# A change to a kernel

A Trainium2 kernel in Tile for eight cores. Each change is traced through the code before it is run; then its result is given, and at the end why.

## The inputs

From the reference program:

~~~python
kernel_name = 'mk_pixart_seq_d2_seqx_r8_95f3ec'
~~~

The reference program's inputs, by name, type and shape, before any split over the cores:

~~~text
x: bfloat16 [1, 1024, 128]
cond_1024: bfloat16 [1, 128]
ctx_1024: bfloat16 [1, 6404, 128]
L0_xcond_ada_w: bfloat16 [128, 768]
L0_xcond_ada_b: bfloat16 [768]
L0_xcond_qkv_w: bfloat16 [128, 384]
L0_xcond_qkv_b: bfloat16 [384]
L0_xcond_self_o_w: bfloat16 [128, 128]
L0_xcond_self_o_b: bfloat16 [128]
L0_xcond_norm2_g: bfloat16 [128]
L0_xcond_norm2_b: bfloat16 [128]
L0_xcond_q_w: bfloat16 [128, 128]
L0_xcond_q_b: bfloat16 [128]
L0_xcond_kv_w: bfloat16 [128, 256]
L0_xcond_kv_b: bfloat16 [256]
L0_xcond_cross_o_w: bfloat16 [128, 128]
L0_xcond_cross_o_b: bfloat16 [128]
L0_xcond_mlp_w1: bfloat16 [128, 512]
L0_xcond_mlp_b1: bfloat16 [512]
L0_xcond_mlp_w2: bfloat16 [512, 128]
L0_xcond_mlp_b2: bfloat16 [128]
L1_xcond_Wq: bfloat16 [128, 128]
L1_xcond_bq: bfloat16 [128]
L1_xcond_Wkv: bfloat16 [128, 256]
L1_xcond_bkv: bfloat16 [256]
L1_xcond_Wp: bfloat16 [128, 128]
L1_xcond_bp: bfloat16 [128]
L1_xcond_Wss_q: bfloat16 [128, 256]
L1_xcond_bss_q: bfloat16 [256]
L1_xcond_Wss_kv: bfloat16 [128, 256]
L1_xcond_bss_kv: bfloat16 [256]
~~~

## The kernel

This version passes the check below.

~~~python
import math
from contextlib import ExitStack
import numpy as np
import ml_dtypes
import concourse.bass as bass
import concourse.tile as tile
from concourse import mybir
F32 = mybir.dt.float32
BF = mybir.dt.bfloat16
ALU = mybir.AluOpType
ACTF = mybir.ActivationFunctionType
AX = mybir.AxisListType
NS = 2
QW = 512 // NS
T = QW // 128
NB = 51
NK = NB * 128
RAW_SHIFT = 55.0 * math.sqrt(8.0)
LIMIT = 1e30
ESC = 1.0 / math.sqrt(8.0)
GROUPS = [list(range(8))]
def input_shard_spec():
    return {}
def _consts():
    p = np.arange(128)[:, None]
    c = np.arange(128)[None, :]
    ident = (p == c).astype(np.float32)
    o4 = np.arange(4)[None, :]
    o36 = np.arange(36)[None, :]
    bv = ((p // 32 == o36 // 9) & (p % 32 < 4)).astype(np.float32)
    cen = ident - 1.0 / 128
    bd = ((p // 32 == c // 32) & (c % 32 < 4)).astype(np.float32)
    e8 = (p % 32 == 8).astype(np.float32)
    hm = (p // 32 == o4).astype(np.float32)
    return np.concatenate([ident, cen, bd, bv, e8, hm], axis=1)
def kernel(tc, ins, outs):
    with ExitStack() as outer:
        _kernel(tc, ins, outs, outer)
def _kernel(tc, ins, outs, outer):
    nc = tc.nc
    V, A, G, PE, SP = nc.vector, nc.scalar, nc.gpsimd, nc.tensor, nc.sync
    out = outs[0]
    F = outer.enter_context(tc.tile_pool(name="flags", bufs=1))
    cnp = _consts().astype(ml_dtypes.bfloat16)
    cst_d = nc.inline_tensor(cnp, name="cst_tab")
    rm = np.zeros((2, 128, 2), np.float32)
    rm[0, :, 0] = 1.0
    rm[1, :, 1] = 1.0
    rm_d = nc.inline_tensor(rm, name="rmask_tab")
    flag = F.tile([128, 4 * T], F32, name="flag")
    V.memset(flag[:], 0.0)
    bad_i = F.tile([1, 1], mybir.dt.int32, name="bad_i")
    def forward(exact, es):
        K = es.enter_context(tc.tile_pool(name="konst", bufs=1))
        W = es.enter_context(tc.tile_pool(name="work", bufs=2))
        Q4 = es.enter_context(tc.tile_pool(name="q4", bufs=4))
        PP = es.enter_context(tc.tile_pool(name="pp", bufs=8))
        PS = es.enter_context(tc.tile_pool(name="ps_s", bufs=2, space=bass.MemoryType.PSUM))
        PA = es.enter_context(tc.tile_pool(name="ps_a", bufs=2, space=bass.MemoryType.PSUM))
        PM = es.enter_context(tc.tile_pool(name="ps_m", bufs=2, space=bass.MemoryType.PSUM))
        es.enter_context(tc.manual_schedule())
        def misc(shape, dt=F32):
            return PM.tile(shape, dt, tag="misc", name="misc")
        pid = SP.partition_id()
        g = SP.snap(pid // 2)
        r = SP.snap(pid % 2)
        x_all = K.tile([128, 8, 128], BF, name="x_all")
        xr = ins["x"][0, :, :].rearrange("(p t) c -> p t c", t=8)
        SP.dma_start(x_all[:, 0:4, :], xr[:, bass.ds(r * 4, 4), :])
        SP.dma_start(x_all[:, 4:8, :], xr[:, bass.ds(4 - r * 4, 4), :])
        condc = K.tile([128, 1], BF, name="condc")
        A.dma_start(condc[:], ins["cond_1024"][0, :].unsqueeze(1))
        ada_w = K.tile([128, 768], BF, name="ada_w")
        A.dma_start(ada_w[:, 0:256], ins["L0_xcond_ada_w"][:, 0:256])
        cst = K.tile([128, cnp.shape[1]], BF, name="cst")
        A.dma_start(cst[:], cst_d[:, :])
        ident = cst[:, 0:128]
        cen = cst[:, 128:256]
        bd = cst[:, 256:384]
        bv = cst[:, 384:420]
        e8 = cst[:, 420:421]
        hmask = cst[:, 421:425]
        def group_cols(src, nsec, name):
            t = K.tile([128, nsec, 32], BF, name=name)
            SP.dma_start(t[:], src[:, :].rearrange("c (s n) -> c s n", s=nsec)[:, :, bass.ds(g * 32, 32)])
            return t
        rows = {}
        rowbuf = K.tile([128, 2944], BF, name="rowbuf")
        V.memset(rowbuf[:, 0:768], 0.0)
        G.memset(rowbuf[:, 768:2944], 0.0)
        rowpos = [0]
        def row(nm, lo, hi, eng):
            o, n = rowpos[0], hi - lo
            rowpos[0] += n
            eng.dma_start(rowbuf[0:1, o:o + n], ins[nm][lo:hi].unsqueeze(0))
            rows[nm] = rowbuf[:, o:o + n]
        def full(nm, lo=None, hi=None, eng=None, rearr=None, shape=None):
            src = ins[nm]
            ap = src[:, :] if lo is None else src[:, lo:hi]
            if rearr:
                ap = ap.rearrange(rearr[0], **rearr[1])
            t = K.tile(shape or list(ap.shape), BF, name="w_" + nm + str(lo) + str(bool(rearr)))
            eng.dma_start(t[:], ap)
            return t
        ones_r = K.tile([128, 128], BF, name="ones_r")
        V.memset(ones_r[:], 0.0)
        V.memset(ones_r[0:1, :], 1.0)
        ones_c = K.tile([128, 1], BF, name="ones_c")
        V.memset(ones_c[:], 1.0)
        mhalf = K.tile([128, NB], F32, name="mhalf")
        V.memset(mhalf[:], -0.5)
        pads = {}
        def zpad(name, shape, eng=V):
            t = pads.get(name)
            if t is None:
                t = pads[name] = K.tile(shape, BF, name=name)
                eng.memset(t[:], 0.0)
            return t
        for nm in ("wk_s", "wq_s", "wq_sr"):
            zpad(nm, [128, 4, 32])
        browp = zpad("browp", [128, 3, 4, 32], G)
        def new_v(name, nb, eng=G):
            t = K.tile([128, nb, 4, 9], BF, name=name)
            eng.memset(t[:, :, :, 8:9], 1.0)
            return t
        zz = K.tile([128, 512], BF, name="zz")
        V.memset(zz[:], 0.0)
        warm_ps = PA.tile([128, 512], F32, tag="acc", name="acc")
        def warm(n, cols=512):
            for _ in range(n):
                PE.matmul(warm_ps[:, 0:cols], zz[:, 0:128], zz[:, 0:cols], start=True, stop=True, skip_group_check=True)
        Vs = new_v("Vs", 8, eng=V)
        ctx = K.tile([128, 9, 128], BF, name="ctx")
        V.memset(ctx[:, 8, :], 0.0)
        for nm in ("wk_0", "wq_0", "wq_0r"):
            zpad(nm, [128, 4, 32])
        row("L0_xcond_ada_b", 0, 768, G)
        qkvw = group_cols(ins["L0_xcond_qkv_w"], 3, "qkvw")
        brow = K.tile([1, 3, 32], BF, name="brow")
        bnames = ["L0_xcond_qkv_b", "L0_xcond_q_b", "L1_xcond_bq"]
        def load_brow(i):
            SP.dma_start(brow[:, i, :], ins[bnames[i]][bass.ds(g * 32, 32)].unsqueeze(0))
        load_brow(0)
        cr = ins["ctx_1024"][0, 0:6400, :].rearrange("(p t) c -> p t c", t=50)
        SP.dma_start(ctx[:, 0:6, :], cr[:, bass.ds(pid * 6, 6), :])
        SP.dma_start(ctx[:, 6:8, :], cr[:, 48:50, :])
        kvw0 = group_cols(ins["L0_xcond_kv_w"], 2, "kvw0")
        for j in range(4):
            SP.dma_start(ctx[32 * j:32 * j + 4, 8, :], ins["ctx_1024"][0, 6400:6404, :])
        load_brow(1)
        load_brow(2)
        V0 = new_v("V0", NB)
        mT = [zpad("M%d" % s_, [128, T, 4, 32], G) for s_ in range(NS)]
        SP.dma_start(ada_w[:, 256:768], ins["L0_xcond_ada_w"][:, 256:768])
        wv_self = full("L0_xcond_qkv_w", 256, 384, SP)
        row("L0_xcond_qkv_b", 256, 384, SP)
        row("L0_xcond_self_o_b", 0, 128, SP)
        wo_self = full("L0_xcond_self_o_w", eng=SP)
        rmask = K.tile([128, 2], F32, name="rmask")
        SP.dma_start(rmask[:], rm_d[bass.ds(r, 1), :, :].rearrange("a p c -> (a p) c"))
        qw0 = group_cols(ins["L0_xcond_q_w"], 1, "qw0")
        row("L0_xcond_norm2_g", 0, 128, SP)
        row("L0_xcond_norm2_b", 0, 128, SP)
        row("L0_xcond_kv_b", 128, 256, SP)
        row("L0_xcond_cross_o_b", 0, 128, SP)
        wo_x = full("L0_xcond_cross_o_w", eng=SP)
        kvw1 = group_cols(ins["L1_xcond_Wkv"], 2, "kvw1")
        wss_kv = full("L1_xcond_Wss_kv", eng=SP)
        row("L1_xcond_bss_kv", 0, 256, SP)
        wss_q = full("L1_xcond_Wss_q", eng=SP)
        row("L1_xcond_bss_q", 0, 256, SP)
        qw1 = group_cols(ins["L1_xcond_Wq"], 1, "qw1")
        w1 = full("L0_xcond_mlp_w1", eng=SP)
        w2 = full("L0_xcond_mlp_w2", eng=SP, rearr=("(j p) c -> p j c", dict(p=128)))
        row("L0_xcond_mlp_b1", 0, 512, SP)
        row("L0_xcond_mlp_b2", 0, 128, SP)
        wv1_full = full("L1_xcond_Wkv", 128, 256, SP)
        row("L1_xcond_bkv", 128, 256, SP)
        row("L1_xcond_bp", 0, 128, SP)
        wp = full("L1_xcond_Wp", eng=SP)
        def ln_stats(xin, n, eps, name):
            st = W.tile([128, n, 6], F32, name="st" + name)
            mv = W.tile([128, n, 2], F32, name="mv" + name)
            for i in range(n):
                V.bn_stats(st[:, i, :], xin[:, i, :])
            for i in range(n):
                V.bn_aggr(mv[:, i, :], st[:, i, :])
            ve = W.tile([128, n], F32, name="ve" + name)
            V.tensor_scalar(ve[:], mv[:, :, 1], eps, None, op0=ALU.add)
            rs = W.tile([128, n], F32, name="rs" + name)
            G.tensor_tensor(rs[:], ve[:], mhalf[:, 0:n], op=ALU.pow)
            return mv, rs
        def ln_stats_x():
            xin = x_all
            st = W.tile([128, 4, 6], F32, name="st0")
            mv = W.tile([128, 4, 2], F32, name="mv0")
            ve = W.tile([128, 4], F32, name="ve0")
            rs = W.tile([128, 4], F32, name="rs0")
            for j in (0, 2):
                for i in (j, j + 1):
                    V.bn_stats(st[:, i, :], xin[:, i, :])
                for i in (j, j + 1):
                    V.bn_aggr(mv[:, i, :], st[:, i, :])
                V.tensor_scalar(ve[:, j:j + 2], mv[:, j:j + 2, 1], 1e-6, None, op0=ALU.add)
                G.tensor_tensor(rs[:, j:j + 2], ve[:, j:j + 2], mhalf[:, j:j + 2], op=ALU.pow)
            return mv, rs
        def ln_apply(xin, n, mv, rs, name):
            xh = W.tile([128, n, 128], BF, name="xh" + name)
            for i in range(n):
                V.tensor_scalar(xh[:, i, :], xin[:, i, :], mv[:, i, 0:1], rs[:, i:i + 1],
                                op0=ALU.subtract, op1=ALU.mult)
            return xh
        def transpose_tiles(xh, n, dst, copy=None):
            pt = misc([128, n, 128], BF)
            for i in range(n):
                PE.transpose(pt[:, i, :], xh[:, i, :], ident)
            (copy or V.tensor_copy)(dst, pt[:])
        th = K.tile([128, 1], F32, name="th")
        A.activation(th[:], condc[:], ACTF.Tanh, scale=0.5)
        c5 = K.tile([128, 1], F32, name="c5")
        V.tensor_scalar(c5[:], condc[:], 0.5, None, op0=ALU.mult)
        sil = K.tile([128, 1], F32, name="sil")
        V.scalar_tensor_tensor(sil[:], th[:], 1.0, c5[:], op0=ALU.add, op1=ALU.mult)
        silb = K.tile([128, 2], BF, name="silb")
        V.tensor_copy(silb[:, 0:1], sil[:])
        V.tensor_tensor(silb[:, 1:2], sil[:], silb[:, 0:1], op=ALU.subtract)
        sil_bc = K.tile([128, 2, 128], BF, name="sil_bc")
        V.tensor_copy(sil_bc[:], silb[:].unsqueeze(2).to_broadcast([128, 2, 128]))
        def mm_chain(dst, pairs):
            for i, (l, rr) in enumerate(pairs):
                PE.matmul(dst, l, rr, start=(i == 0), stop=(i == len(pairs) - 1))
        def mod_col(dst, w, b):
            mm_chain(dst, [(w, silb[:, 0:1]), (w, silb[:, 1:2]), (b, ones_r[:, 0:1])])
        mv0, rs0 = ln_stats_x()
        warm(4)
        adab = rows["L0_xcond_ada_b"]
        cp = misc([128, 2])
        mod_col(cp[:, 0:1], ada_w[:, 0:128], adab[:, 0:128])
        mod_col(cp[:, 1:2], ada_w[:, 128:256], adab[:, 128:256])
        sc1 = K.tile([128, 1], F32, name="sc1")
        V.tensor_scalar(sc1[:], cp[:, 1:2], 1.0, None, op0=ALU.add)
        sh1 = K.tile([128, 1], BF, name="sh1")
        V.tensor_copy(sh1[:], cp[:, 0:1])
        warm(3)
        def pad_w(src, scale, name):
            t = zpad(name, [128, 4, 32])
            s4 = src.rearrange("c (h d) -> c h d", d=8)
            if scale is None:
                V.tensor_copy(t[:, :, 0:8], s4)
            else:
                V.tensor_scalar(t[:, :, 0:8], s4, scale, None, op0=ALU.mult)
            return t
        def flat(t):
            return t[:].rearrange("p h d -> p (h d)")
        wk_s = pad_w(qkvw[:, 1, :], sc1[:], "wk_s")
        wq_s = pad_w(qkvw[:, 0, :], sc1[:], "wq_s")
        wq_sr = pad_w(qkvw[:, 0, :], None, "wq_sr")
        wv_s = K.tile([128, 32], BF, name="wv_s")
        V.tensor_scalar(wv_s[:], qkvw[:, 2, :], sc1[:], None, op0=ALU.mult)
        V.tensor_copy(browp[0:1, 0, :, 0:8], brow[:, 0, :].rearrange("o (h d) -> o h d", d=8))
        def q_bias(wraw, col, i, name):
            p = misc([128, 1])
            mm_chain(p[:], [(flat(wraw), col), (browp[:, i, :, :].rearrange("o h d -> o (h d)"), ones_r[:, 0:1])])
            t = K.tile([128, 1], F32, name=name)
            V.tensor_copy(t[:], p[:])
            return t
        xT = K.tile([128, 8, 128], BF, name="xT")
        xTf = xT[:].rearrange("p t c -> p (t c)")
        KsT = K.tile([128, 1024], BF, name="KsT")
        cown = K.tile([128, 6, 128], BF, name="cown")
        cloc = K.tile([128, 3, 128], BF, name="cloc")
        cT = K.tile([128, 8, 768], BF, name="cT")
        def cblk(b, n=1):
            if b < 48:
                return cT[:, b // 6, (b % 6) * 128:(b % 6 + n) * 128]
            return cloc[:, b - 48:b - 48 + n, :].rearrange("p t c -> p (t c)")
        def bcast(dst, src):
            with tc.collective(replica_groups=GROUPS, shared_outs=[dst], sems=1) as cc:
                (recv,) = cc.sems
                inc = cc.remote_dma_broadcast_einops(dst, src, remote_sem=recv, repeat="R p f -> S p R f")
                cc.wait_inc(recv, inc, acquire=[dst])
        def mask_heads(q, split=False):
            q4 = Q4.tile([128, 4, QW], BF, tag="q4", name="q4")
            for h in range(4):
                if split and h >= 2:
                    A.activation(q4[:, h, :], q[:], ACTF.Copy, scale=hmf[:, h:h + 1])
                else:
                    V.tensor_scalar(q4[:, h, :], q[:], hmask[:, h:h + 1], None, op0=ALU.mult)
            return q4
        def q_proj(wq, xTs, qb, name):
            p = misc([128, QW])
            PE.matmul(p[:], flat(wq), xTs, start=True, stop=True)
            q = W.tile([128, QW], BF, name=name)
            V.tensor_scalar(q[:], p[:], qb[:], None, op0=ALU.add)
            return q
        prog = {}
        ctp = PA.tile([128, 6, 128], BF, tag="acc", name="acc")
        for i in (0, 3):
            for k in range(3):
                PE.transpose(ctp[:, i + k, :], ctx[:, i + k, :], ident)
        warm(1)
        hmf = K.tile([128, 4], F32, name="hmf")
        nm0 = W.tile([128, 4], F32, name="nm0")
        V.scalar_tensor_tensor(nm0[:], mv0[:, :, 0], -1.0, rs0[:], op0=ALU.mult, op1=ALU.mult)
        xh0 = W.tile([128, 4, 128], BF, name="xhx")
        for i in (0, 1):
            V.tensor_scalar(xh0[:, i, :], x_all[:, i, :], mv0[:, i, 0:1], rs0[:, i:i + 1],
                            op0=ALU.subtract, op1=ALU.mult)
        for i in (2, 3):
            A.activation(xh0[:, i, :], x_all[:, i, :], ACTF.Identity, scale=rs0[:, i:i + 1], bias=nm0[:, i:i + 1])
        qb_s = q_bias(wq_sr, sh1[:], 0, "qb_s")
        e8f = K.tile([128, 1], F32, name="e8f")
        V.tensor_copy(e8f[:], e8)
        for i in (0, 1):
            A.copy(cown[:, 3 * i:3 * i + 3, :], ctp[:, 3 * i:3 * i + 3, :])
        bcast(cT[:], cown[:].rearrange("p t c -> p (t c)"))
        V.tensor_copy(hmf[:], hmask)
        st1 = W.tile([128, 4, 6], F32, name="st1")
        for i in range(4):
            V.bn_stats(st1[:, i, :], x_all[:, 4 + i, :])
        transpose_tiles(xh0, 4, xT[:, 0:4, :])
        warm(1, 256)
        mv1 = W.tile([128, 4, 2], F32, name="mv1")
        for i in range(4):
            V.bn_aggr(mv1[:, i, :], st1[:, i, :])
        ve1 = W.tile([128, 4], F32, name="ve1")
        V.tensor_scalar(ve1[:], mv1[:, :, 1], 1e-6, None, op0=ALU.add)
        rs1 = W.tile([128, 4], F32, name="rs1")
        G.tensor_tensor(rs1[:], ve1[:], mhalf[:, 0:4], op=ALU.pow)
        p = misc([128, 512])
        PE.matmul(p[:], flat(wk_s), xTf[:, 0:512], start=True, stop=True)
        A.activation(KsT[:, 0:512], p[:], ACTF.Identity, bias=e8f[:])
        qs0 = q_proj(wq_s, xTf[:, 0:QW], qb_s, "qs0")
        def v_self(i0, eng=V.tensor_copy):
            p = misc([128, 4, 32])
            for i in range(4):
                PE.matmul(p[:, i, :], xT[:, i0 + i, :], wv_s[:], start=True, stop=True)
            eng(Vs[:, i0:i0 + 4, :, 0:8], p[:].rearrange("p b (h d) -> p b h d", d=8))
        v_self(0, A.copy)
        prog["vs"] = 4
        warm(1)
        q_self = [None if exact else mask_heads(qs0, True)]
        def x_half1():
            xh = ln_apply(x_all[:, 4:8, :], 4, mv1, rs1, "x")
            transpose_tiles(xh, 4, xT[:, 4:8, :])
            p = misc([128, 512])
            PE.matmul(p[:], flat(wk_s), xTf[:, 512:1024], start=True, stop=True)
            V.tensor_scalar(KsT[:, 512:1024], p[:], e8, None, op0=ALU.add)
            prog["ks"] = 8
            v_self(4)
            prog["vs"] = 8
            yield (200, 0)
            qs1 = q_proj(wq_s, xTf[:, QW:2 * QW], qb_s, "qs1")
            if exact:
                for s_, q_ in enumerate((qs0, qs1)):
                    q_ = run(max_shift(KsT, q_, [(0, 512), (512, 1024)], False, 0.0, mT[s_]))
                    q_self[s_:] = [mask_heads(q_)]
            else:
                q_self.append(mask_heads(qs1))
            V.tensor_copy(browp[0:1, 1:3, :, 0:8], brow[:, 1:3, :].rearrange("o i (h d) -> o i h d", d=8))
            prog["qs1"] = 1
            yield (200, 500)
        prog["ks"] = 4
        class Phase:
            def __init__(self, KT, Vt, qfn, nfull, rem, requires, on_done, kn, vn):
                self.KT, self.Vt, self.qfn, self.nfull, self.rem = KT, Vt, qfn, nfull, rem
                self.requires, self.on_done, self.kn, self.vn = requires, on_done, kn, vn
                self.acc = None
                self.jobs = [Job(self, kb) for kb in range(nfull + (1 if rem else 0))]
                self.jobs[-1].last = True
                self.jobs[0].first = True
        class Job:
            def __init__(self, ph, kb):
                self.ph, self.kb = ph, kb
                self.rem = kb == ph.nfull
                self.last = self.first = False
            def qk(self):
                ph, kb = self.ph, self.kb
                q4, q = ph.qfn()
                need(ph.kn, kb)
                self.S = misc([128, 1, QW]) if self.rem else PS.tile([128, 4, QW], F32, tag="S", name="S")
                kt = ph.KT[:, kb * 128:(kb + 1) * 128]
                if self.rem:
                    PE.matmul(self.S[:, 0, :], kt, q[:], start=True, stop=True)
                    return
                for i in range(2):
                    PE.matmul(self.S[:, 2 * i:2 * i + 2, :].rearrange("p h q -> p (h q)"), kt,
                              q4[:, 2 * i:2 * i + 2, :].rearrange("p h q -> p (h q)"), start=True, stop=True)
            def exp(self):
                self.P = PP.tile([128, 4, QW], BF, tag="P", name="P")
                if self.rem:
                    A.activation(self.P[:, 0, :], self.S[:, 0, :], ACTF.Exp, scale=ESC)
                else:
                    A.activation(self.P[:], self.S[:], ACTF.Exp, scale=ESC)
            def av(self):
                ph, kb = self.ph, self.kb
                need(ph.vn, kb)
                if ph.acc is None:
                    ph.acc = PA.tile([128, 512], F32, tag="acc", name="acc")
                    PE.matmul(ph.acc[:, 0:T * 36], zz[:, 0:128], zz[:, 0:T * 36], start=True, stop=False, skip_group_check=True)
                stop = kb == ph.nfull - 1 and not ph.rem
                for t in range(T):
                    if self.rem:
                        PE.matmul(ph.acc[:, t * 36:t * 36 + 36], self.P[:, 0, t * 128:(t + 1) * 128],
                                  ph.Vt[:, kb, :, :].rearrange("p h d -> p (h d)"), start=False, stop=True,
                                  skip_group_check=True)
                        continue
                    for h in range(4):
                        o = t * 36 + h * 9
                        PE.matmul(ph.acc[:, o:o + 9], self.P[:, h, t * 128:(t + 1) * 128], ph.Vt[:, kb, h, :],
                                  start=False, stop=stop, skip_group_check=True)
        def need(name, kb):
            if name is None:
                return
            gname = name[0]
            while prog.get(name[1], 0) <= kb:
                next(gens[gname])
        chain_q, bulk_q = [], []
        def step(queue):
            while queue:
                try:
                    return next(queue[0]) or (110, 250)
                except StopIteration:
                    queue.pop(0)
            return None
        def drain(gen):
            while gen in chain_q or gen in bulk_q:
                if gen in chain_q:
                    if step(chain_q) == (0, 0):
                        step(bulk_q)
                else:
                    step(bulk_q)
        def attn_post(acc, last):
            c = acc[:, 0:T * 36].rearrange("p (t h d) -> p t h d", h=4, d=9)
            rec = W.tile([128, T, 4], F32, name="rec")
            V.reciprocal(rec[:], c[:, :, :, 8])
            oc = W.tile([128, T * 36], BF, name="oc")
            V.tensor_tensor(oc[:, 0:T * 32].rearrange("p (t h d) -> p t h d", h=4, d=8), c[:, :, :, 0:8],
                            rec[:].unsqueeze(3).to_broadcast([128, T, 4, 8]), op=ALU.mult)
            if exact:
                return oc[:, 0:T * 32]
            if last == 2:
                A.copy(oc[:, T * 32:T * 36].rearrange("p (t h) -> p t h", h=4), c[:, :, :, 8])
                return oc[:, 0:T * 36]
            ext = W.tile([128, T, 4], F32, name="ext")
            V.tensor_tensor(ext[:], c[:, :, :, 8], rec[:], op=ALU.max)
            V.tensor_tensor(oc[:, T * 32:T * 36] if last else flag[:], flag[:], ext[:].rearrange("p t h -> p (t h)"), op=ALU.max)
            return oc[:, 0:T * 36] if last else oc[:, 0:T * 32]
        def exchange(src, n, dt, name):
            ev = W.tile([128, 8, n], dt, name=name)
            with tc.collective(replica_groups=GROUPS, shared_outs=[ev[:]], sems=1) as cc:
                (recv,) = cc.sems
                inc = cc.remote_dma_broadcast_einops(ev[:], src, remote_sem=recv, repeat="R p f -> S p R f")
                cc.wait_inc(recv, inc, acquire=[ev[:]])
            return ev
        def gather_o(acc, wait, last=0):
            src = attn_post(acc, last)
            n = src.shape[-1]
            ev = exchange(src, n, BF, "evl%d" % last if last else "ev")
            for _ in range(wait):
                yield (0, 0)
            e5 = ev[:, :, 0:T * 32].rearrange("p (g r) (t n) -> p r t g n", r=2, t=T)
            eg = W.tile([128, 2, T, 4, 32], BF, name="eg")
            pt = misc([128, 2, T, 128], BF)
            oT = W.tile([128, 2, T, 128], BF, name="oT")
            def turn(rr):
                for t in range(T):
                    PE.transpose(pt[:, rr, t, :], eg[:, rr, t, :, :].rearrange("p g n -> p (g n)"), ident)
            if last == 2:
                V.tensor_copy(eg[:, 0], e5[:, 0])
                A.copy(eg[:, 1], e5[:, 1])
                turn(0)
                turn(1)
                if not exact:
                    fl = ev[:, :, T * 32:T * 36]
                    fm = W.tile([128, 4], F32, name="fm")
                    V.tensor_reduce(fm[:, 0:1], fl, axis=AX.XY, op=ALU.max)
                    V.tensor_reduce(fm[:, 1:2], fl, axis=AX.XY, op=ALU.min)
                    V.scalar_tensor_tensor(fm[:, 2:3], fm[:, 0:1], LIMIT, D["fm0"][:], op0=ALU.is_gt, op1=ALU.add)
                    fb = W.tile([128, 1], BF, name="fb")
                    V.scalar_tensor_tensor(fb[:], fm[:, 1:2], 1.0 / LIMIT, fm[:, 2:3], op0=ALU.is_lt, op1=ALU.add)
                V.tensor_copy(oT[:, 0], pt[:, 0])
                A.copy(oT[:, 1], pt[:, 1])
                if not exact:
                    p = misc([1, 1])
                    PE.matmul(p[:], fb[:], ones_c[:], start=True, stop=True)
                    V.tensor_copy(bad_i[:], p[:])
            else:
                for rr in range(2):
                    V.tensor_copy(eg[:, rr], e5[:, rr])
                for rr in range(2):
                    turn(rr)
                V.tensor_copy(oT[:], pt[:])
                if last == 1 and not exact:
                    fm = W.tile([128, 1], F32, name="fmf")
                    V.tensor_reduce(fm[:], ev[:, :, T * 32:T * 36], axis=AX.XY, op=ALU.max)
                    D["fm0"] = K.tile([128, 1], F32, name="fm0")
                    V.tensor_scalar(D["fm0"][:], fm[:], LIMIT, None, op0=ALU.is_gt)
            yield
            return oT
        def o_proj_own(oT, wm):
            p = misc([128, T, 128])
            for t in range(T):
                for rr in range(2):
                    PE.matmul(p[:, t, :], oT[:, rr, t, :], wm[:, rr, :], start=(rr == 0), stop=(rr == 1))
            return p
        def idle_warm(n):
            p = misc([128, 512])
            for _ in range(n):
                PE.matmul(p[:], zz[:, 0:128], zz[:], start=True, stop=True)
        def ln_T(xin, eps, name, wait=3, keep=False):
            mv, rs = ln_stats(xin, T, eps, name)
            for _ in range(wait):
                yield (0, 0)
            h = ln_apply(xin, T, mv, rs, name)
            for _ in range(1):
                yield (0, 0)
            hT = W.tile([128, T, 128], BF, name="hT" + name)
            if keep:
                idle_warm(3)
            transpose_tiles(h, T, hT[:])
            if keep:
                idle_warm(1)
            yield
            return hT[:].rearrange("p t c -> p (t c)")
        x1 = [None] * NS
        q0 = [None] * NS
        q1 = [None] * NS
        x3e = [None] * NS
        wk_0 = pad_w(kvw0[:, 0, :], None, "wk_0")
        K0T = K.tile([128, NK], BF, name="K0T")
        idle = [False]
        def ctx_prep0():
            transpose_tiles(ctx[:, 6:9, :], 3, cloc[:], A.copy if idle[0] else None)
            yield (200, 300)
            for i in range(0, NB, 3):
                lo, hi = i * 128, (i + 3) * 128
                p = misc([128, 384])
                PE.matmul(p[:], flat(wk_0), cblk(i, 3), start=True, stop=True)
                if idle[0]:
                    A.activation(K0T[:, lo:hi], p[:], ACTF.Identity, bias=e8f[:])
                else:
                    V.tensor_scalar(K0T[:, lo:hi], p[:], e8, None, op0=ALU.add)
                if hi == NK:
                    V.tensor_tensor(K0T[:, 6400:NK], K0T[:, 6400:NK], bd, op=ALU.mult)
                prog["k0"] = i + 3
                yield (200, 520)
                if i % 6 == 3 or i + 3 >= NB:
                    b0 = i - i % 6
                    n = min(6, NB - b0)
                    p = misc([128, 6, 32])
                    for k in range(n):
                        PE.matmul(p[:, k, :], cblk(b0 + k), kvw0[:, 1, :], start=True, stop=True)
                    V.tensor_copy(V0[:, b0:b0 + n, :, 0:8], p[:, 0:n, :].rearrange("p b (h d) -> p b h d", d=8))
                    if b0 + n == NB:
                        V0l = V0[:, 50, :, :].rearrange("p h d -> p (h d)")
                        V.tensor_tensor(V0l, V0l, bv, op=ALU.mult)
                    prog["v0"] = b0 + n
                    yield (200, 330)
        def mod_row(dst, w, b):
            mm_chain(dst, [(sil_bc[:, 0, :], w), (sil_bc[:, 1, :], w), (ones_r[:], b)])
        def col_bc(col, name):
            t = K.tile([128, 128], BF, name=name)
            V.tensor_copy(t[:], col.to_broadcast([128, 128]))
            return t
        D = {}
        def out_bias(vcol, wo, brow_, gate_, name):
            vb = col_bc(vcol, name + "b")
            yield (170, 250)
            p = misc([128, 128])
            mm_chain(p[:], [(vb[:], wo[:]), (ones_r[:], brow_)])
            t = K.tile([128, 128], F32, name=name)
            if gate_ is None:
                V.tensor_copy(t[:], p[:])
            else:
                V.tensor_tensor(t[:], p[:], gate_, op=ALU.mult)
            D[name] = t
        def masked(wo, gated, name):
            t = K.tile([128, 2, 128], BF, name=name)
            src = wo[:]
            if gated is not None:
                tmp = K.tile([128, 128], F32, name=name + "t")
                V.tensor_tensor(tmp[:], wo[:], gated, op=ALU.mult)
                src = tmp[:]
            for i in range(2):
                V.tensor_scalar(t[:, i, :], src, rmask[:, i:i + 1], None, op0=ALU.mult)
            D[name] = t
        def setup_self():
            gp = misc([128, 2, 128])
            mod_row(gp[:, 0, :], ada_w[:, 256:384], adab[:, 256:384])
            mod_row(gp[:, 1, :], ada_w[:, 640:768], adab[:, 640:768])
            gate = K.tile([128, 2, 128], F32, name="gate")
            V.tensor_copy(gate[:], gp[:])
            D["gate"] = gate
            yield
            p = misc([128, 1])
            mm_chain(p[:], [(wv_self[:], sh1[:]), (rows["L0_xcond_qkv_b"][:], ones_r[:, 0:1])])
            yield from out_bias(p[:], wo_self, rows["L0_xcond_self_o_b"][:], gate[:, 0, :], "bias_s")
            masked(wo_self, gate[:, 0, :], "wos")
            xb = K.tile([128, 4, 128], F32, name="xb")
            V.tensor_tensor(xb[:], x_all[:, 0:4, :], D["bias_s"][:].unsqueeze(1).to_broadcast([128, 4, 128]), op=ALU.add)
            D["xb"] = xb
            yield
            p = misc([128, 2])
            PE.matmul(p[:, 0:1], rows["L0_xcond_norm2_g"][:], ones_r[:, 0:1], start=True, stop=True)
            PE.matmul(p[:, 1:2], rows["L0_xcond_norm2_b"][:], ones_r[:, 0:1], start=True, stop=True)
            n2g = K.tile([128, 1], F32, name="n2g")
            V.tensor_copy(n2g[:], p[:, 0:1])
            n2b = K.tile([128, 1], BF, name="n2b")
            V.tensor_copy(n2b[:], p[:, 1:2])
            D["wq_0"] = pad_w(qw0[:, 0, :], n2g[:], "wq_0")
            wq_0r = pad_w(qw0[:, 0, :], None, "wq_0r")
            yield
            D["qb_0"] = q_bias(wq_0r, n2b[:], 1, "qb_0")
            yield
        def setup_late():
            p = misc([128, 1])
            PE.matmul(p[:], rows["L0_xcond_kv_b"][:], ones_r[:, 0:1], start=True, stop=True)
            yield from out_bias(p[:], wo_x, rows["L0_xcond_cross_o_b"][:], None, "bias_x")
            masked(wo_x, None, "wox")
            yield
            cp2 = misc([128, 8])
            bq_ = rows["L1_xcond_bss_q"]
            bk_ = rows["L1_xcond_bss_kv"]
            mod_col(cp2[:, 0:1], ada_w[:, 384:512], adab[:, 384:512])
            yield (90, 0)
            mod_col(cp2[:, 1:2], wss_q[:, 128:256], bq_[:, 128:256])
            yield (90, 0)
            mod_col(cp2[:, 2:3], wss_kv[:, 128:256], bk_[:, 128:256])
            yield (90, 0)
            mod_col(cp2[:, 4:5], ada_w[:, 512:640], adab[:, 512:640])
            yield (90, 0)
            mod_col(cp2[:, 5:6], wss_q[:, 0:128], bq_[:, 0:128])
            yield (90, 0)
            mod_col(cp2[:, 6:7], wss_kv[:, 0:128], bk_[:, 0:128])
            shs = K.tile([128, 3], BF, name="shs")
            V.tensor_copy(shs[:], cp2[:, 0:3])
            scs = K.tile([128, 3], F32, name="scs")
            V.tensor_scalar(scs[:], cp2[:, 4:7], 1.0, None, op0=ALU.add)
            yield
            wkv1 = K.tile([128, 64], BF, name="wkv1")
            V.tensor_scalar(wkv1[:], kvw1[:].rearrange("c s n -> c (s n)"), scs[:, 2:3], None, op0=ALU.mult)
            yield (170, 250)
            p = misc([128, 64])
            PE.matmul(p[:], cen, wkv1[:], start=True, stop=True)
            wkv1c = K.tile([128, 64], BF, name="wkv1c")
            V.tensor_copy(wkv1c[:], p[:])
            D["wkv1c"] = wkv1c
            yield
            w1s = K.tile([128, 512], BF, name="w1s")
            V.tensor_scalar(w1s[:], w1[:], scs[:, 0:1], None, op0=ALU.mult)
            D["w1s"] = w1s
            p = misc([128, 4])
            for j in range(4):
                mm_chain(p[:, j:j + 1], [(w1[:, j * 128:(j + 1) * 128], shs[:, 0:1]),
                                         (rows["L0_xcond_mlp_b1"][:, j * 128:(j + 1) * 128], ones_r[:, 0:1])])
                yield (90, 0)
            b1 = K.tile([128, 4], F32, name="b1")
            V.tensor_copy(b1[:], p[:])
            D["b1"] = b1
            yield
            gate = D["gate"]
            gh = K.tile([128, 128], F32, name="gh")
            V.tensor_scalar(gh[:], gate[:, 1, :], 0.5, None, op0=ALU.mult)
            w2s = K.tile([128, 4, 128], BF, name="w2s")
            V.tensor_tensor(w2s[:], w2[:], gh[:].unsqueeze(1).to_broadcast([128, 4, 128]), op=ALU.mult)
            D["w2s"] = w2s
            p = misc([128, 128])
            PE.matmul(p[:], ones_r[:], rows["L0_xcond_mlp_b2"][:], start=True, stop=True)
            bias_m = K.tile([128, 128], F32, name="bias_m")
            V.tensor_tensor(bias_m[:], p[:], gate[:, 1, :], op=ALU.mult)
            D["bias_m"] = bias_m
            yield
            D["wq_1"] = pad_w(qw1[:, 0, :], scs[:, 1:2], "wq_1")
            wq_1r = pad_w(qw1[:, 0, :], None, "wq_1r")
            yield (170, 250)
            D["qb_1"] = q_bias(wq_1r, shs[:, 1:2], 2, "qb_1")
            yield
            p = misc([128, 1])
            mm_chain(p[:], [(wv1_full[:], shs[:, 2:3]), (rows["L1_xcond_bkv"][:], ones_r[:, 0:1])])
            yield from out_bias(p[:], wp, rows["L1_xcond_bp"][:], None, "bias_p")
            yield
        K1T = K.tile([128, NK], BF, name="K1T")
        V1 = new_v("V1", NB)
        D["k1tm"] = []
        for i_ in range(2):
            t_ = zpad("k1tm%d" % i_, [128, 8, 4, 32], G)
            G.memset(t_[:, :, :, 8:9], 1.0)
            D["k1tm"].append(t_)
        def ctx_stats():
            st = K.tile([128, 9, 6], F32, name="stc")
            mv = K.tile([128, 9, 2], F32, name="mvc")
            ve = K.tile([128, 9], F32, name="vec")
            rs = K.tile([128, 9], F32, name="rsc")
            rg = K.tile([128, 8, 6], F32, name="rsg")
            rstd = K.tile([128, NB], F32, name="rstd")
            for k in range(9):
                V.bn_stats(st[:, k, :], ctx[:, k, :])
                if k % 3 == 2:
                    yield (20, 600)
            for k in range(9):
                V.bn_aggr(mv[:, k, :], st[:, k, :])
            V.tensor_scalar(ve[:], mv[:, :, 1], 1e-5, None, op0=ALU.add)
            yield (20, 700)
            for lo, hi in ((0, 5), (5, 9)):
                G.tensor_tensor(rs[:, lo:hi], ve[:, lo:hi], mhalf[:, lo:hi], op=ALU.pow)
            bcast(rg[:], rs[:, 0:6])
            D["rstd"] = rstd, rs, rg
            yield (20, 0)
        def ctx_prep1():
            k1tm = D["k1tm"]
            rstd, rs, rg = D["rstd"]
            V.tensor_copy(rstd[:, 48:NB], rs[:, 6:9])
            V.tensor_copy(rstd[:, 0:48].rearrange("p (r f) -> p r f", f=6), rg[:])
            wkv1c = D["wkv1c"]
            def k1_piece(b0, i):
                kt = k1tm[b0 // 6 % 2]
                pt = misc([128, 3, 128], BF)
                for k in range(3):
                    PE.transpose(pt[:, k, :], kt[:, i - b0 + k, :, :].rearrange("p h d -> p (h d)"), ident)
                V.tensor_copy(K1T[:, i * 128:(i + 3) * 128], pt[:].rearrange("p b c -> p (b c)"))
                if i + 3 == NB:
                    V.tensor_tensor(K1T[:, 6400:NK], K1T[:, 6400:NK], bd, op=ALU.mult)
                    V1l = V1[:, 50, :, :].rearrange("p h d -> p (h d)")
                    V.tensor_tensor(V1l, V1l, bv, op=ALU.mult)
                    prog["v1"] = NB
                prog["k1"] = i + 3
            todo = []
            for i in range(0, NB, 6):
                n = min(6, NB - i)
                p = misc([128, 6, 64])
                for k in range(n):
                    PE.matmul(p[:, k, :], cblk(i + k), wkv1c[:], start=True, stop=True)
                rb = rstd[:, i:i + n].unsqueeze(2).unsqueeze(3).to_broadcast([128, n, 4, 8])
                for sec, dst in ((0, k1tm[i // 6 % 2][:, 0:n, :, 0:8]), (1, V1[:, i:i + n, :, 0:8])):
                    V.tensor_tensor(dst, p[:, 0:n, sec * 32:(sec + 1) * 32].rearrange("p b (h d) -> p b h d", d=8),
                                    rb, op=ALU.mult)
                prog["v1"] = min(i + n, 50)
                yield (240, 620)
                for a_ in todo:
                    k1_piece(*a_)
                    yield (200, 270)
                todo = [(i, j) for j in range(i, i + n, 3)]
            for a_ in todo:
                k1_piece(*a_)
                yield (200, 270)
        def max_shift(KT, q, chunks, rem, shift, M):
            q4 = mask_heads(q)
            mx = W.tile([128, T, 4, len(chunks) + rem], F32, name="mx")
            yield
            for t in range(T):
                for h in range(4):
                    own = [(NK - 128 + 32 * h, NK - 128 + 32 * h + 4)] if rem else []
                    for ci, (lo, hi) in enumerate(chunks + own):
                        p = misc([128, 512])
                        PE.matmul(p[:, 0:hi - lo], q4[:, h, t * 128:(t + 1) * 128], KT[:, lo:hi], start=True, stop=True)
                        V.tensor_reduce(mx[:, t, h, ci:ci + 1], p[:, 0:hi - lo], axis=AX.X, op=ALU.max)
                        yield (263, 600)
            m1 = W.tile([128, T, 4, 1], F32, name="m1")
            V.tensor_reduce(m1[:], mx[:], axis=AX.X, op=ALU.max)
            V.tensor_scalar(M[:, :, :, 8:9], m1[:], -1.0, -shift, op0=ALU.mult, op1=ALU.add)
            yield
            p = misc([128, T, 128])
            for t in range(T):
                PE.matmul(p[:, t, :], M[:, t, :, :].rearrange("p h d -> p (h d)"), ident, start=True, stop=True)
            q2 = W.tile([128, QW], BF, name="q2")
            V.tensor_tensor(q2[:], p[:].rearrange("p t c -> p (t c)"), q[:], op=ALU.add)
            yield
            return q2
        ALL = [(lo, min(lo + 512, 6400)) for lo in range(0, 6400, 512)]
        def run(gen):
            while True:
                try:
                    next(gen)
                except StopIteration as e:
                    return e.value
        def self_chain(s, acc):
            oT = yield from gather_o(acc, 3)
            drain(gens["setup_self"])
            p = o_proj_own(oT, D["wos"])
            x1[s] = K.tile([128, T, 128], F32, name="x1_%d" % s)
            V.tensor_tensor(x1[s][:], p[:], D["xb"][:, s * T:(s + 1) * T, :], op=ALU.add)
            hT = yield from ln_T(x1[s], 1e-6, "n", 2, s == 0)
            q = q_proj(D["wq_0"], hT, D["qb_0"], "q0")
            if s == 0:
                idle_warm(3)
            if exact:
                need(("prep0", "k0"), 50)
                q = yield from max_shift(K0T, q, ALL, True, 0.0, mT[s])
            q0[s] = (mask_heads(q, s == 0), q)
            yield
        def cross_chain(s, acc):
            oT = yield from gather_o(acc, 5)
            drain(gens["late"])
            p = o_proj_own(oT, D["wox"])
            x2 = W.tile([128, T, 128], F32, name="x2")
            V.tensor_tensor(x2[:], x1[s][:], D["bias_x"][:].unsqueeze(1).to_broadcast([128, T, 128]), op=ALU.add)
            V.tensor_tensor(x2[:], p[:], x2[:], op=ALU.add)
            hT = yield from ln_T(x2, 1e-6, "n")
            hx = W.tile([128, 4, QW], BF, name="hx")
            for j in range(4):
                p = misc([128, QW])
                PE.matmul(p[:], D["w1s"][:, j * 128:(j + 1) * 128], hT, start=True, stop=True)
                V.tensor_scalar(hx[:, j, :], p[:], D["b1"][:, j:j + 1], None, op0=ALU.add)
                yield
            k0 = math.sqrt(2.0 / math.pi)
            sq_ = W.tile([128, 4, QW], BF, name="gsq")
            V.tensor_tensor(sq_[:], hx[:], hx[:], op=ALU.mult)
            V.tensor_scalar(sq_[:], sq_[:], 0.044715 * k0, k0, op0=ALU.mult, op1=ALU.add)
            V.tensor_tensor(sq_[:], sq_[:], hx[:], op=ALU.mult)
            for _ in range(4):
                yield (0, 0)
            tn = W.tile([128, 4, QW], BF, name="gth")
            A.activation(tn[:], sq_[:], ACTF.Tanh)
            gl = W.tile([128, 4, QW], BF, name="gl")
            V.scalar_tensor_tensor(gl[:], tn[:], 1.0, hx[:], op0=ALU.add, op1=ALU.mult)
            for _ in range(3):
                yield (0, 0)
            p = misc([128, T, 128])
            for t in range(T):
                for j in range(4):
                    PE.matmul(p[:, t, :], gl[:, j, t * 128:(t + 1) * 128], D["w2s"][:, j, :], start=(j == 0), stop=(j == 3))
            x3 = W.tile([128, T, 128], F32, name="x3")
            V.tensor_tensor(x3[:], x2[:], D["bias_m"][:].unsqueeze(1).to_broadcast([128, T, 128]), op=ALU.add)
            V.tensor_tensor(x3[:], p[:], x3[:], op=ALU.add)
            hT = yield from ln_T(x3, 1e-5, "n")
            q = q_proj(D["wq_1"], hT, D["qb_1"], "q1")
            yield
            need(("prep1", "k1"), 50 if exact else 7)
            if exact:
                q2 = yield from max_shift(K1T, q, ALL, True, 0.0, mT[s])
            else:
                q2 = yield from max_shift(K1T, q, [(0, 512), (512, 1024)], False, RAW_SHIFT, mT[s])
            q1[s] = (mask_heads(q2), q2)
            x3p = W.tile([128, T, 128], F32, name="x3p")
            V.tensor_tensor(x3p[:], x3[:], D["bias_p"][:].unsqueeze(1).to_broadcast([128, T, 128]), op=ALU.add)
            x3e[s] = exchange(x3p[:].rearrange("p t c -> p (t c)"), QW, F32, "x3e")
            yield
        ov = out[0, :, :].rearrange("(p t) c -> p t c", t=8)
        def final_chain(s, acc):
            oT = yield from gather_o(acc, 5, 2 if s == NS - 1 else 1)
            ys = []
            for rr in range(2):
                p = misc([128, T, 128])
                for t in range(T):
                    PE.matmul(p[:, t, :], oT[:, rr, t, :], wp[:], start=True, stop=True)
                y = W.tile([128, T, 128], BF, name="y")
                V.tensor_tensor(y[:], p[:], x3e[s][:, rr, :].rearrange("p (t c) -> p t c", c=128), op=ALU.add)
                ys.append(y)
            if s == NS - 1 and not exact:
                D["bad"] = nc.values_load(bad_i[0:1, 0:1], min_val=0, max_val=384)
            for rr in range(2):
                t0 = 4 * rr + T * s
                (SP if rr else A).dma_start(ov[:, t0:t0 + T, :], ys[rr][:])
            yield
        gens = {}
        gens["xh1"] = x_half1()
        gens["prep0"] = ctx_prep0()
        gens["setup_self"] = setup_self()
        gens["late"] = setup_late()
        gens["prep1"] = ctx_prep1()
        gens["cstat"] = ctx_stats()
        phases = []
        def chain(name, fn, s):
            def done(ph):
                gens[name] = fn(s, ph.acc)
                chain_q.append(gens[name])
            return done
        for s in range(NS):
            phases.append(Phase(KsT, Vs, lambda s=s: (q_self[s], None), 8, False, ["xh1"] if s else [], chain("c_self%d" % s, self_chain, s),
                                ("xh1", "ks"), ("xh1", "vs")))
        for s in range(NS):
            phases.append(Phase(K0T, V0, lambda s=s: q0[s], 50, True, ["c_self%d" % s],
                                chain("c_x%d" % s, cross_chain, s), ("prep0", "k0"), ("prep0", "v0")))
        for s in range(NS):
            phases.append(Phase(K1T, V1, lambda s=s: q1[s], 50, True, ["c_x%d" % s],
                                chain("c_f%d" % s, final_chain, s), ("prep1", "k1"), ("prep1", "v1")))
        jobs = [j for ph in phases for j in ph.jobs]
        bulk_q += [gens["xh1"], gens["setup_self"], gens["prep0"], gens["cstat"], gens["late"], gens["prep1"]]
        pend = []
        n = len(jobs)
        ahead = 0
        pe = dve = 0
        def issue_qk(upto):
            nonlocal ahead
            while ahead <= min(upto, n - 1):
                j = jobs[ahead]
                if j.first:
                    for r_ in j.ph.requires:
                        flush()
                        if r_.startswith("c_self"):
                            idle[0] = True
                            drain(gens["setup_self"])
                        if r_ in gens:
                            drain(gens[r_])
                        idle[0] = False
                j.qk()
                ahead += 1
        def flush():
            for j in pend:
                j.av()
                if j.last:
                    j.ph.on_done(j.ph)
            pend.clear()
        if exact:
            drain(gens["xh1"])
        issue_qk(1)
        if not exact:
            next(gens["xh1"])
        for i, j in enumerate(jobs):
            j.exp()
            flush()
            pe, dve = min(pe, 0) + 170, min(dve, 0) + 750
            c = step(chain_q) or (0, 0)
            pe, dve = pe - c[0], dve - c[1]
            while pe > 0 and dve > 0:
                c = step(bulk_q)
                if c in (None, (0, 0)):
                    break
                pe, dve = pe - c[0], dve - c[1]
            pend.append(j)
            issue_qk(i + 2)
        flush()
        while step(chain_q) is not None:
            pass
        return D.get("bad")
    with ExitStack() as es:
        bad = forward(False, es)
    with tc.If(bad > 0, preferred_fallthrough_block=False):
        with ExitStack() as es:
            forward(True, es)
~~~

## The check

Each version is built for the chip and then run in the instruction-level simulator with its race detector on. The run must end, and the outputs must be finite and agree with the reference within bounds. A version can fail by a data race, a semaphore race, a deadlock, NaN or inf, wrong values, a read of memory that it has not written, or a refusal by the build. The simulator fills memory that was never written with NaN and refuses most reads of bytes that still belong to an earlier tile. Tile gives a tile its slot at its first write; tiles of one tag take their slots in the order in which the code first writes them, while other ready work may be reordered; a deadlock over slots is found when the kernel is built.

## Change 1, to the kernel above

~~~diff
--- before.py
+++ after.py
@@ -378,10 +378,10 @@
                 ph, kb = self.ph, self.kb
                 q4, q = ph.qfn()
                 need(ph.kn, kb)
-                self.S = misc([128, 1, QW]) if self.rem else PS.tile([128, 4, QW], F32, tag="S", name="S")
+                self.S = ph.acc[:, 512 - QW:512].unsqueeze(1) if self.rem else PS.tile([128, 4, QW], F32, tag="S", name="S")
                 kt = ph.KT[:, kb * 128:(kb + 1) * 128]
                 if self.rem:
-                    PE.matmul(self.S[:, 0, :], kt, q[:], start=True, stop=True)
+                    PE.matmul(self.S[:, 0, :], kt, q[:], start=True, stop=True, skip_group_check=True)
                     return
                 for i in range(2):
                     PE.matmul(self.S[:, 2 * i:2 * i + 2, :].rearrange("p h q -> p (h q)"), kt,
@@ -505,9 +505,9 @@
                     PE.matmul(p[:, t, :], oT[:, rr, t, :], wm[:, rr, :], start=(rr == 0), stop=(rr == 1))
             return p
         def idle_warm(n):
-            p = misc([128, 512])
+            p = phases[NS - 1].acc[:, 128:512]
             for _ in range(n):
-                PE.matmul(p[:], zz[:, 0:128], zz[:], start=True, stop=True)
+                PE.matmul(p, zz[:, 0:128], zz[:, 0:384], start=True, stop=True, skip_group_check=True)
         def ln_T(xin, eps, name, wait=3, keep=False):
             mv, rs = ln_stats(xin, T, eps, name)
             for _ in range(wait):
@@ -517,7 +517,7 @@
                 yield (0, 0)
             hT = W.tile([128, T, 128], BF, name="hT" + name)
             if keep:
-                idle_warm(3)
+                idle_warm(4)
             transpose_tiles(h, T, hT[:])
             if keep:
                 idle_warm(1)
@@ -783,7 +783,7 @@
             hT = yield from ln_T(x1[s], 1e-6, "n", 2, s == 0)
             q = q_proj(D["wq_0"], hT, D["qb_0"], "q0")
             if s == 0:
-                idle_warm(3)
+                idle_warm(4)
             if exact:
                 need(("prep0", "k0"), 50)
                 q = yield from max_shift(K0T, q, ALL, True, 0.0, mT[s])
@@ -851,7 +851,7 @@
                 D["bad"] = nc.values_load(bad_i[0:1, 0:1], min_val=0, max_val=384)
             for rr in range(2):
                 t0 = 4 * rr + T * s
-                (SP if rr else A).dma_start(ov[:, t0:t0 + T, :], ys[rr][:])
+                (SP if rr or s < NS - 1 else A).dma_start(ov[:, t0:t0 + T, :], ys[rr][:])
             yield
         gens = {}
         gens["xh1"] = x_half1()
@@ -887,7 +887,8 @@
                 j = jobs[ahead]
                 if j.first:
                     for r_ in j.ph.requires:
-                        flush()
+                        if r_ not in gens:
+                            flush()
                         if r_.startswith("c_self"):
                             idle[0] = True
                             drain(gens["setup_self"])
~~~

### Trace

1. The hunks in order.
 - `Job.qk`: a remainder job's `S` changes from a `misc` tile (pool `ps_m`) to columns `512 - QW:512` of `ph.acc` (pool `ps_a`, tag `acc`). QW = 256, so columns 256..511. Its matmul gains `skip_group_check=True`.
 - `idle_warm`: the target changes from a `misc` tile to `phases[NS - 1].acc[:, 128:512]`, that is `phases[1].acc`, with 384 moving columns and `start=True`.
 - `ln_T`: `idle_warm(3)` becomes 4.
 - `self_chain`: `idle_warm(3)` becomes 4.
 - `final_chain`: for s = 0 both output DMAs are issued by SP.
 - `issue_qk`: `flush()` runs only if `r_ not in gens`.

2. Shapes and operands. T = 2, so the attention sums lie in `ph.acc[:, 0:72]`, and a [128, 512] F32 tile is exactly one 2 KiB bank. `ph.acc[:, 256:512].unsqueeze(1)` is [128, 1, 256], and `self.S[:, 0, :]` is [128, 256], matching `q[:]`. The warm writes [128, 384] from `zz[:, 0:384]`; `zz` is memset whole. TensorE writes PSUM and ScalarE reads it, so all are legal. Columns are disjoint: 0..71 against 128..511 and 256..511.

3. Is `ph.acc` already a tile when used? Phase jobs are 0..7, 8..15, 16..66, 67..117, and so on. The remainder of phase 2 is job 66, issued by `issue_qk(i + 2)` at i = 64. `flush()` in that same trip has run av(63), and `ph.acc` was made at av(16), in trip 17. It exists.
 For `idle_warm`: phase 0 ends with av(7) in trip 8, which creates c_self0. `phases[1].acc` is made at av(8) in trip 9. The chain takes one step per trip:
 - trips 8, 9, 10: the three waits of `gather_o(acc, 3)`
 - trip 11: the yield before `return oT`
 - trips 12, 13: the two `ln_T` waits
 - trip 14: `ln_apply` and one more wait

 Still in trip 14, `issue_qk(16)` reaches the first job of phase 2, whose requirement c_self0 is drained. That runs `idle_warm(4)`, `idle_warm(1)` and then `idle_warm(4)` of `self_chain`. The tile exists, so no None is indexed.

4. Is that tile still live for the warm writes? `attn_post` for phase 1 runs only after av(15), in trip 16. Between av(8) and that point only its own slot holds it; the other of the two `acc` slots is phase 0's. No write lands on released bytes.

5. What do the warm matmuls do to the accumulation bits? `av` opens once with `PE.matmul(ph.acc[:, 0:T * 36], zz..., start=True, stop=False...)`; all later ones use `start=False`. The PSUM page of the Trainium skill states that a matmul with the first-in-group flag clears the written-bits of the whole 2 KiB bank on every quadrant it writes, whichever columns it names, leaving data alone; a later matmul without the flag overwrites where the bit is clear.
 The warm has 128 output partitions, so all four quadrants. In trip 14, av(8)..av(13) are in the bank. After the warms, bits for columns 0..71 are clear. av(14) then goes `start=False` into `ph.acc[:, o:o + 9]` and overwrites the sums of six blocks. av(15) adds. Query half 1 of the self-attention thus sees key blocks 6 and 7 of 8. Disjoint columns do not close this; it is a fault.

6. The same test for the remainder job. In trip 64, before job 66's matmul, av(16)..av(63) are in phase 2's bank: key blocks 0..47. The remainder matmul has `start=True` on 128 partitions of that bank, so its bits are cleared. av(64), block 48, overwrites all 72 columns, setting the bits; av(65) adds block 49, and av(66) adds the remainder. Blocks 0..47 are lost. Phases 3, 4 and 5 follow the same pattern.
 Could order rescue it? TensorE matmuls complete in program order, and the block runs under `manual_schedule`. Tile has no reason to move the remainder behind av(65). `skip_group_check=True` only names a skipped check; it does not set flags back.

7. Is the corruption finite? Column 8 of each head, the denominator, is overwritten together with the numerator. `attn_post` divides by sums of the exponentials of the last blocks: positive and finite, with ones in `V` column 8 (masked by `bv` in the last block). So each result is an average over about 260 keys rather than 6404. No NaN arises from this, and the range flag need not trip.
 If `bad` did trip, the exact pass uses the same `qk` and loses the same sums, so it repairs nothing.

8. Does the shared bank create a race? ScalarE reads `self.S` in exp(66) while TensorE has av(65) for the same bank in trip 66. Both are accesses to one tile, and Tile orders same-bank accesses of two engines within a tensor. The av(65) and exp(66) are serialized either way, and neither needs the other's result, so no cycle appears. `attn_post` reads only after av of the last job.

9. The `flush()` guard. At job 8 (trip 6), "xh1" is in `gens`, so av is left to the next trip. At job 16, c_self0 has been in `gens` since trip 8. At job 67 (trip 65), c_self1 was registered in trip 16. Job 118 needs c_x0, registered in trip 67; job 169 needs c_x1, registered in trip 118. No requirement is met unregistered, and the pending av runs in the next trip's `flush()`. Only order changes; this place closes.

10. The DMA hunk. For s = 0 both writes go from SP, with `t0` = 0 and 4, disjoint rows of `ov`; `ys` tiles were written by VectorE first. SP may issue plain copies. Harmless.

11. Weighing. Steps 5 and 6 lose sums on every schedule; step 5 is met first, in self-attention, and step 6 then drops 48 of 51 key blocks in each cross phase. Nothing earlier stops the build or the run, and the values stay finite. The remaining doubt is the size of the attention share in the output against the bounds, and whether the simulator clears bits bank-wide as silicon does. The forecast is wrong values.

Verdict before the run: it gives wrong values (chance of passing: 14 in 100).

### Result

The version produced NaN or inf.

~~~text
concourse.bass_interp.WorkerFailure: Worker process crashed during simulation: 1 (exit code 1), 2 (exit code 1), 3 (exit code 1), 4 (exit code 1), 5 (exit code 1), 6 (exit code 1), 7 (exit code 1), 8 (exit code 1)
Worker 1 raised bass_rust.NonfiniteError: rec_3507 has 1656 nonfinite elements, 20.21484375%
(The other workers' errors are in this exception's `raised`, and on stderr.)
~~~

## Why change 1 failed

Another version passed the same check. Against the failing version (the hunks that bear on the fault; 3 others are left out):

~~~diff
--- before.py
+++ after.py
@@ -381,7 +381,7 @@
                 self.S = ph.acc[:, 512 - QW:512].unsqueeze(1) if self.rem else PS.tile([128, 4, QW], F32, tag="S", name="S")
                 kt = ph.KT[:, kb * 128:(kb + 1) * 128]
                 if self.rem:
-                    PE.matmul(self.S[:, 0, :], kt, q[:], start=True, stop=True, skip_group_check=True)
+                    PE.matmul(self.S[:, 0, :], kt, q[:], start=False, stop=True, skip_group_check=True)
                     return
                 for i in range(2):
                     PE.matmul(self.S[:, 2 * i:2 * i + 2, :].rearrange("p h q -> p (h q)"), kt,
@@ -397,7 +397,8 @@
                 need(ph.vn, kb)
                 if ph.acc is None:
                     ph.acc = PA.tile([128, 512], F32, tag="acc", name="acc")
-                    PE.matmul(ph.acc[:, 0:T * 36], zz[:, 0:128], zz[:, 0:T * 36], start=True, stop=False, skip_group_check=True)
+                    cur[0] = ph.acc
+                    PE.matmul(ph.acc[:], zz[:, 0:128], zz[:], start=True, stop=False, skip_group_check=True)
                 stop = kb == ph.nfull - 1 and not ph.rem
                 for t in range(T):
                     if self.rem:
@@ -505,9 +506,9 @@
                     PE.matmul(p[:, t, :], oT[:, rr, t, :], wm[:, rr, :], start=(rr == 0), stop=(rr == 1))
             return p
         def idle_warm(n):
-            p = phases[NS - 1].acc[:, 128:512]
+            p = cur[0][:, 128:512 - QW]
             for _ in range(n):
-                PE.matmul(p, zz[:, 0:128], zz[:, 0:384], start=True, stop=True, skip_group_check=True)
+                PE.matmul(p, zz[:, 0:128], zz[:, 0:384 - QW], start=False, stop=True, skip_group_check=True)
         def ln_T(xin, eps, name, wait=3, keep=False):
             mv, rs = ln_stats(xin, T, eps, name)
             for _ in range(wait):
@@ -530,6 +531,7 @@
         wk_0 = pad_w(kvw0[:, 0, :], None, "wk_0")
         K0T = K.tile([128, NK], BF, name="K0T")
         idle = [False]
+        cur = [None]
         def ctx_prep0():
             transpose_tiles(ctx[:, 6:9, :], 3, cloc[:], A.copy if idle[0] else None)
             yield (200, 300)
~~~

The message says that a `rec` tile, the output of `V.reciprocal(rec[:], c[:, :, :, 8])`, was nonfinite. Its denominators had lost most of their terms.

The rule is on the PSUM page of the Trainium skill: a first-in-group matmul clears the written-bits of its whole 2 KiB bank on the quadrants it writes. Both `start=True` matmuls, the remainder one into `ph.acc[:, 512 - QW:512]` and the one in `idle_warm`, share the bank of the running sums. In phase 2, av(16)..av(63) precede the remainder matmul. av(64) then overwrites, leaving blocks 48, 49 and the remainder.

Likely this hit a final phase. There `max_shift` uses keys 0..1023 and `RAW_SHIFT`, so the full sum is at least about exp(-55), 1.3e-24. Without blocks 0..7 that floor is gone: if all 260 remaining keys lie about 40 or more lower in the exponent, the reciprocal of the denominator overflows. The message does not name the phase.

The repair cures this. The opening matmul zeroes all 512 columns with `start=True`; the remainder and warm matmuls use `start=False` and add onto zeros. `cur` names the current bank.

On a chip the same sums would be lost by that page's measured rule, so the harm is real there (not run); it raises no error itself.

The trace in hindsight. Step 7 went wrong: "positive and finite, with ones in `V` column 8" and "No NaN arises from this". It assumed that exponentials of the surviving keys cannot underflow. The printed `RAW_SHIFT = 55.0 * math.sqrt(8.0)` with `[(0, 512), (512, 1024)]` shows otherwise. The shift is taken from the maximum over blocks 0..7, exactly blocks that step 6 found lost, so nothing bounds the remaining denominator below. How far the other scores lie beneath that maximum depends on inputs that are not printed, so the overflow was a possibility rather than a certainty.

Step 11 inherited the error in "the values stay finite".

Steps 5 and 6 found the real cause, and their counts hold: six blocks lost in phase 1, 48 in each later phase, 260 keys left. The passing version has neither loss. The original kernel was protected by `misc` tiles, which lie in another bank than `acc`. The message's 20.21484375% makes 1656 a share of 8192, not of the 1024 elements of one `rec`.

To carry over. When a scratch matmul moves into the bank of an open accumulation, check whether its `start=True` clears that bank's bits. Then check whether the terms that survive still include those the softmax shift was computed from, since a lost floor can turn wrong sums into a nonfinite reciprocal.
